# A change to a kernel

A Trainium2 kernel in raw Bass. Each change is traced through the code before it is run; then its result is given, and at the end why.

## The inputs

The reference program's inputs, by name, type and shape:

~~~text
L0_attn_h_t: float32 [16, 512, 256]
L0_attn_W_DQ: float32 [256, 32]
L0_attn_b_DQ: float32 [32]
L0_attn_W_UQ: float32 [32, 1024]
L0_attn_b_UQ: float32 [1024]
L0_attn_W_DKV: float32 [256, 32]
L0_attn_b_DKV: float32 [32]
L0_attn_W_UK: float32 [32, 1024]
L0_attn_b_UK: float32 [1024]
L0_attn_W_UV: float32 [32, 1024]
L0_attn_b_UV: float32 [1024]
L0_attn_W_QR: float32 [32, 256]
L0_attn_b_QR: float32 [256]
L0_attn_W_KR: float32 [256, 32]
L0_attn_b_KR: float32 [32]
L0_attn_W_O: float32 [1024, 256]
L0_attn_b_O: float32 [256]
L0_ffn_W1: float32 [1024, 256]
L0_ffn_b1: float32 [1024]
L0_ffn_W2: float32 [256, 1024]
L0_ffn_b2: float32 [256]
~~~

## The kernel

This version passes the check below. Parts that the changes do not touch are left out, as marked.

~~~python
from contextlib import ExitStack
import concourse.bass as bass
from concourse import mybir
F32 = mybir.dt.float32
F32R = mybir.dt.float32r
ALU = mybir.AluOpType
ACT = mybir.ActivationFunctionType
AX = mybir.AxisListType
P = 128
SLOTS, SEGS = 8, 4
TASKS_A = {(0, 1): "X0", (0, 2): "X1", (0, 3): "K", (1, 2): "Q0", (2, 0): "S", (2, 1): "Q1", (2, 3): "R1",
           (3, 1): "Q2", (4, 1): "Q3", (5, 1): "Q4", (5, 3): "V", (6, 1): "Q5", (6, 3): "R0",
           (7, 1): "Q6", (7, 3): "Q7"}
TASKS_F = {(0, 0): "H0", (0, 2): "H1", (1, 0): "H2", (1, 2): "H3", (2, 0): "H4", (2, 2): "H5", (3, 0): "H6",
           (3, 2): "H7", (4, 1): "O0", (4, 2): "O1", (5, 0): "Y0", (5, 2): "Y1", (6, 0): "Y2", (6, 2): "T0",
           (7, 0): "T1", (7, 2): "Y3"}
class Step:
    def __init__(self, s, nb, parity=None):
        self.s, self.full = s, parity is not None
        self.par = parity if self.full else s % 2
        live = lambda b: self.full or 0 <= b < nb
        self.ln, self.qk, self.sm, self.out, self.ffn = (live(s + d) for d in ((2, 1, 0, -1, -2)))
    def has_a(self, task):
        return self.sm if task == "R1" else self.qk
    def has_f(self, task):
        return self.ffn if task[0] in "HY" else self.out
def layer_kernel(nc, x, W_DQ, b_DQ, W_UQ, b_UQ, W_DKV, b_DKV, W_UK, b_UK, W_UV, b_UV, W_QR, b_QR, W_KR, b_KR,
                 W_O, b_O, W1, b1, W2, b2, out):
    NB, S, D = x.shape
    DC = W_DQ.shape[1]
    DR = W_KR.shape[1]
    H = W_QR.shape[1] // DR
    DK = W_UQ.shape[1] // H
    F = W1.shape[0]
    KD = D // P
    NF = F // P
    NT = S // P
    W = DC + DR
    G = 4
    NG = H // G
    KQ = 3 * DC + 2
    SCALE = float(DK + DR) ** -0.5
    MAGIC = 1.5 * 2.0 ** 23
    EPS = 1e-5
    assert (S, D, DC, DR, DK, H) == (512, 256, 32, 32, 128, SLOTS) and NT == SEGS and F == 1024 and NB % 2 == 0
    ctx = ExitStack()
    with ctx:
        def sb(name, shape, dt=F32):
            return ctx.enter_context(nc.sbuf_tensor(name, shape, dt))
        def sem(name):
            return ctx.enter_context(nc.semaphore(name))
        bank = [ctx.enter_context(nc.psum_tensor(n, [P, 512], F32))
                for n in ("bST0", "bST1", "bMX0", "bMX1", "bU", "bL", "bGA", "bGF")]
        ST, MX, U, L, GA, GF = bank[0:2], bank[2:4], bank[4], bank[5], bank[6], bank[7]
        ident = sb("ident", [P, P])
# ... lines 56 to 62 left out
        AQ = sb("AQ", [KQ, H, 2, W], F32R)
        AC = sb("AC", [KQ, H], F32R)
        M = sb("M", [P, NG, D])
        battn = sb("battn", [P, D])
        b2row = sb("b2row", [P, D])
        b1col = sb("b1col", [P, NF])
        w1T = sb("w1T", [P, KD, F], F32R)
        w2T = sb("w2T", [P, NF, D], F32R)
# ... lines 71 to 75 left out
        KA = [sb(f"KA{i}", [P, S], F32R) for i in range(2)]
        KB = [sb(f"KB{i}", [P, S], F32R) for i in range(2)]
        V = [sb(f"V{i}", [P, NT, DC]) for i in range(2)]
        QA = sb("QA", [P, H, S], F32R)
        QB = sb("QB", [W + G, H, S], F32R)
# ... lines 81 to 84 left out
        E = sb("E", [P, H, NT, S])
# ... lines 86 to 100 left out
        Ef = E[:, :, :, :].rearrange("p h t s -> p (h t s)")
        w1n = Ef[:, 0:2048].rearrange("p (n d) -> p n d", n=NF)
        w2n = Ef[:, 2048:4096].rearrange("p (n f) -> p n f", n=KD)
        wo = Ef[:, 4096:6144].rearrange("p (h n) -> p h n", h=H)
        wuq = Ef[0:DC, 6144:7168]
        wuk = Ef[0:DC, 7168:8192]
        wuv = Ef[0:DC, 8192:9216]
        LQ = Ef[:, 9216:9216 + H * KQ].rearrange("p (h c) -> p h c", h=H)
        RK = Ef[:, 10240:10240 + H * (DC + 1)].rearrange("p (h c) -> p h c", h=H)
        uvT = Ef[:, 10624:10880].rearrange("p (h c) -> p h c", h=H)
        buvb = Ef[:, 11008:12032].rearrange("p (h c) -> p h c", h=H)
        AF = Ef[0:KQ, 12032:12032 + H * (W + 1)].rearrange("p (h c) -> p h c", h=H)
        alr = Ef[0:KQ, 12608:12608 + H * (W + 1)].rearrange("p (h c) -> p h c", h=H)
        brow = Ef[0:H, 15910:15910 + 3 * P].rearrange("h (k p) -> h k p", k=3)
        b1row = Ef[0:H, 13696:13696 + P]
        ones128 = Ef[:, 13312:13440]
        bot = Ef[:, 13440:13696]
        wabs = Ef[:, 13824:15872]
        gsum = Ef[:, 15900:15902]
        gcol = Ef[:, 15902:15904]
        grec = Ef[:, 15904:15906]
        w_at = sem("w_at")
        w_ff = sem("w_ff")
        cst = sem("cst")
        su_pe = sem("su_pe")
        su_dve = sem("su_dve")
        su_act = sem("su_act")
        row_sent = sem("row_sent")
# ... lines 129 to 131 left out
        ga_free = sem("ga_free")
# ... lines 133 to 137 left out
        qh_done = sem("qh_done")
        mx_full = sem("mx_full")
        mx_done = sem("mx_done")
# ... lines 141 to 164 left out
        o_sent = [sem(f"o_sent{i}") for i in range(2)]
        def wait(eng, s, value):
            if isinstance(value, int) and value <= 0:
                return
            eng.wait_ge(s, value)
        N_AT, N_FF = 23, 4
        def a_index(st, task):
            mine = [t for t in TASKS_A.values() if st.has_a(t)].index(task)
            return mine if not st.full and st.s == -1 else st.s * len(TASKS_A) + (len(TASKS_A) - 1) + mine
        def f_index(st, task):
            mine = [t for t in TASKS_F.values() if st.has_f(t)].index(task)
            return mine if not st.full and st.s == 1 else (st.s - 2) * len(TASKS_F) + 4 + mine
        def before(st):
            return Step(st.s - 1, NB, 1 - st.par) if st.full else Step(st.s - 1, NB)
# ... lines 179 to 181 left out
                return (st.s - 3) * len(TASKS_F) + 4 + mine + 1
            p = Step(st.s - 1, NB)
            return f_index(p, task) + 1 if p.has_f(task) else 0
        def steps(eng, body, attention_weights=None, ffn_weights=None):
            body(Step(-2, NB))
            if attention_weights:
                attention_weights()
            body(Step(-1, NB))
            if ffn_weights:
                ffn_weights()
            body(Step(0, NB))
            body(Step(1, NB))
            with eng.Fori(1, NB // 2 - 1) as pair:
                body(Step(pair * 2, NB, 0))
                body(Step(pair * 2 + 1, NB, 1))
            for s in range(NB - 2, NB + 2):
                body(Step(s, NB))
        block = ctx.enter_context(nc.Block())
        @block.sync
        def _(sp):
            def loads(arrived):
                def at(dst, src):
                    with nc.allow_non_contiguous_dma(reason="short bias columns, once"):
                        sp.dma_start(dst, src).then_inc(arrived, 16)
                return at
            at = loads(w_at)
            sp.dma_start(xln[:, :, :], x[0].rearrange("(t p) d -> p t d", p=P)).then_inc(x_in, 16)
            for j, w in enumerate((W_DKV, W_KR, W_DQ)):
                at(wk[:, :, j * DC:(j + 1) * DC], w.rearrange("(k p) c -> p k c", p=P))
            at(wuq, W_UQ)
            at(wuk, W_UK)
            at(wuv, W_UV)
            for j in range(2):
                at(bk[j * W:j * W + DC, :], b_DKV.rearrange("(c a) -> c a", a=1))
                at(bk[j * W + DC:(j + 1) * W, :], b_KR.rearrange("(c a) -> c a", a=1))
            for j in range(3):
                at(bc[j * DC:(j + 1) * DC, :], b_DQ.rearrange("(c a) -> c a", a=1))
                at(AF[j * DC:(j + 1) * DC, :, DC:W], W_QR.rearrange("c (h r) -> c h r", h=H))
            for j in range(2):
                at(AF[3 * DC + j:3 * DC + j + 1, :, DC:W], b_QR.rearrange("(a h r) -> a h r", a=1, h=H))
            for j, b in enumerate((b_UQ, b_UK, b_UV)):
                at(brow[:, j, :], b.rearrange("(h p) -> h p", p=P))
            at(wo, W_O.rearrange("(h p) n -> p h n", p=P))
            at(bot, b_O.rearrange("(a n) -> a n", a=1).broadcast_to([P, D]))
            at = loads(w_ff)
            at(w1n, W1.rearrange("(n p) d -> p n d", p=P))
            at(w2n, W2.rearrange("(n p) f -> p n f", p=P))
            at(b1row, b1.rearrange("(n p) -> n p", p=P))
            at(b2row[:, :], b2.rearrange("(a n) -> a n", a=1).broadcast_to([P, D]))
            sp.wait_ge(su_dve, 9)
            sp.dma_start(AQ[KQ - 1:KQ, :, 0, :].bitcast(F32), alr[KQ - 1:KQ, :, 0:W]).then_inc(row_sent, 16)
            with nc.allow_non_contiguous_dma(reason="eight numbers"):
                sp.dma_start(AC[KQ - 1:KQ, :].bitcast(F32), alr[KQ - 1:KQ, :, W]).then_inc(row_sent, 16)
            def step(st):
                s = st.s
                if st.out:
                    wait(sp, gf_free, f_after_prev(st, "Y3"))
                    b = s - 1
                    sp.dma_start(x2[1 - st.par][:, :, :],
                                 x[bass.ds(b, 1)].rearrange("a (t p) d -> p (a t) d", p=P)).then_inc(xr_in, 16)
                if st.ln and not (not st.full and s == -2):
                    wait(sp, ga_full, a_index(st, "X1") + 1)
                    sp.dma_start(xln[:, :, :],
                                 x[bass.ds(s + 2, 1)].rearrange("a (t p) d -> p (a t) d", p=P)).then_inc(x_in, 16)
                if st.ffn:
                    for t in range(NT):
                        sp.wait_ge(gf_free, f_index(st, f"Y{t}") + 1)
                        sp.dma_start(out[bass.ds(s - 2, 1), t * P:(t + 1) * P, :].rearrange("a p d -> p (a d)"),
                                     ob[:, t % 2, :]).then_inc(o_sent[t % 2], 16)
            steps(sp, step)
            for i in range(2):
                sp.wait_ge(o_sent[i], 8 * NB * NT + 16)
        @block.gpsimd
        def _(pool):
            g = nc.gpsimd
            g.memset(ident[:, :], 0.0).then_inc(cst, 1)
            g.memset(headmask[:, :], 0.0).then_inc(cst, 1)
            pool.wait_ge(cst, 2)
            g.affine_select(out=ident[:, :], in_=ident[:, :], compare_op=ALU.not_equal, fill=1.0, base=0,
                            pattern=[[-1, P]], channel_multiplier=1).then_inc(cst, 1)
            g.affine_select(out=headmask[:, :], in_=headmask[:, :], compare_op=ALU.not_equal, fill=1.0, base=-W,
                            pattern=[[-1, G]], channel_multiplier=1).then_inc(cst, 1)
            g.memset(ones32[:, :], 1.0).then_inc(o_sent[0], 16)
            g.memset(neghalf[:, :], -0.5).then_inc(o_sent[1], 16)
            g.memset(ones128, 1.0).then_inc(cst, 1)
            g.memset(shift[:, :, :].bitcast(F32), 0.0).then_inc(cst, 1)
            pool.wait_ge(cst, 6)
            def step(st):
                s = st.s
                for h in range(SLOTS):
                    if st.out and h == 0:
                        pool.wait_ge(xr_in, s * 16)
                        g.tensor_tensor(x2[1 - st.par][:, :, :], x2[1 - st.par][:, :, :],
                                        battn[:, None, :].broadcast_to([P, NT, D]), ALU.add).then_inc(xb_done, 1)
                    for t in range(SEGS):
                        if st.ln and h == 4 and t == 2:
                            pool.wait_ge(ve_done, s + 3)
                            g.tensor_tensor(rstd[:, 0, :], vareps[:, 0, :], neghalf[:, :], ALU.pow).then_inc(rs_done, 1)
                        if st.out and h == 5 and t == 2:
                            pool.wait_ge(ve2_done, s)
                            g.tensor_tensor(rstd[:, 1, :], vareps[:, 1, :], neghalf[:, :], ALU.pow).then_inc(rs2_done, 1)
                        if st.out and h == 6 and t == 3:
                            pool.wait_ge(yln_done, s)
                            g.tensor_tensor(x2[1 - st.par][:, :, :], x2[1 - st.par][:, :, :],
                                            b2row[:, None, :].broadcast_to([P, NT, D]), ALU.add).then_inc(x2b_done, 1)
                        if st.sm and t >= 1:
                            pool.wait_ge(e_done, s * H * NT + h * NT + t + 1)
                            if t == 1 and h % G == 0:
                                wait(pool, l_full, s * NG + h // G)
                            if t > 1:
                                pool.wait_ge(es_done, s * 3 * H + 3 * h + t - 1)
                            first = E[:, h, 0, :] if t == 1 else esum[:, h % G, :]
                            g.tensor_tensor(esum[:, h % G, :], first, E[:, h, t, :], ALU.add).then_inc(es_done, 1)
                        task = TASKS_F.get((h, t), "")
                        if st.ffn and st.sm and task.startswith("H"):
                            f = int(task[1])
                            pool.wait_ge(hh_done, (s - 2) * NF + f + 1)
                            g.tensor_tensor(hl[:, f, :], hf, hh[:, f, :], ALU.subtract).then_inc(hl_done, 1)
            steps(pool, step)
        @block.scalar
        def _(act):
            a = nc.scalar
            def ffn_weights():
                act.wait_ge(w_ff, 16 * N_FF)
                for j in range(2):
                    if j:
                        act.wait_ge(su_act, 1)
                    a.activation(wabs, Ef[:, 2048 * j:2048 * (j + 1)], ACT.Abs,
                                 accum_out=gsum[:, j:j + 1]).then_inc(su_act, 1)
            def step(st):
                s = st.s
                for h in range(SLOTS):
                    for t in range(SEGS):
                        if st.sm:
                            n = s * H * NT + h * NT + t
                            if t == 0:
                                wait(act, pv_full, (s - 1) * NG * NT + (h // G + 1) * NT)
                                wait(act, es_done, (s - 1) * 3 * H + 3 * h + 3)
                            act.wait_ge(st_full, n + 1)
                            a.activation(E[:, h, t, :], ST[t % 2][:, :], ACT.Exp, scale=SCALE).then_inc(e_done, 1)
                        task = TASKS_A.get((h, t), "")
                        if task and st.has_a(task):
                            n = a_index(st, task)
                            act_a_task(st, task, n)
                        task = TASKS_F.get((h, t), "")
                        if task and st.has_f(task):
                            act_f_task(st, task, f_index(st, task))
            def act_a_task(st, task, n):
                kind = task[0]
                b = st.s + 1
                if kind in "XKVR":
                    act.wait_ge(ga_full, n + 1)
                if kind == "X":
                    a.activation(xT[:, int(task[1]), :], GA[:, :], ACT.Copy).then_inc(ga_free, 1)
                elif kind == "K":
                    wait(act, c_done, 2 * b)
                    for j in range(3):
                        q = slice(j * DC, (j + 1) * DC)
# ... lines 340 to 368 left out
            def act_f_task(st, task, n):
                kind = task[0]
                if kind == "T":
                    act.wait_ge(gf_full, n + 1)
                    a.activation(yh[:, int(task[1]), :], GF[:, :], ACT.Copy).then_inc(yh_done, 1)
                elif kind == "H":
                    f = int(task[1])
                    act.wait_ge(gf_full, n + 1)
                    if f:
                        act.wait_ge(hl_done, (st.s - 2) * NF + f)
                    if f == 0:
                        for i in range(2):
                            act.wait_ge(o_sent[i], 8 * NT * (st.s - 2) + 16)
                    a.activation(hf, GF[:, :], ACT.Relu, bias=b1col[:, f:f + 1]).then_inc(gf_free, 1)
            steps(act, step, None, ffn_weights)
        @block.vector
        def _(dve):
            v = nc.vector
            done = [0]
            def su(ins):
                done[0] += 1
                ins.then_inc(su_dve, 1)
            v.memset(cq[3 * DC:KQ, :].bitcast(F32), 1.0)
            for i in range(2):
                v.memset(KB[i][W:W + G, :].bitcast(F32), 1.0)
            def attention_weights():
                dve.wait_ge(cst, 6)
                dve.wait_ge(w_at, 16 * N_AT)
                su(v.tensor_copy(identr[:, :], ident[:, :]))
                dve.wait_ge(su_pe, 1)
                tq = bank[0][:, 0:H * DC].rearrange("p (h c) -> p h c", h=H)
                tk = bank[0][:, H * DC:2 * H * DC].rearrange("p (h c) -> p h c", h=H)
                tv = bank[1][:, 0:H * DC].rearrange("p (h c) -> p h c", h=H)
                tb = bank[1][:, H * DC:H * DC + 3 * H].rearrange("p (k h) -> p k h", k=3)
                for j in range(3):
                    v.tensor_copy(LQ[:, :, j * DC:(j + 1) * DC], tq)
                for j in range(2):
                    v.tensor_copy(LQ[:, :, 3 * DC + j], tb[:, 0, :])
                v.tensor_copy(RK[:, :, 0:DC], tk)
                v.tensor_copy(RK[:, :, DC], tb[:, 1, :])
                v.tensor_copy(uvT, tv)
                su(v.tensor_copy(buvb, tb[:, 2, :, None].broadcast_to([P, H, P])))
                dve.wait_ge(su_pe, 2)
                prod = bank[2][0:KQ, 0:H * (DC + 1)].rearrange("p (h c) -> p h c", h=H)
                su(v.tensor_copy(AF[:, :, 0:DC], prod[:, :, 0:DC]))
                su(v.tensor_copy(AF[:, :, W], prod[:, :, DC]))
                dve.wait_ge(su_dve, 4)
                su(v.tensor_copy(AQ[:, :, 0, :], AF[:, :, 0:W]))
                su(v.tensor_copy(AC[:, :], AF[:, :, W]))
                dve.wait_ge(su_dve, 6)
                v.tensor_tensor(alr[:, :, 0:W], AF[:, :, 0:W], AQ[:, :, 0, :], ALU.subtract)
                su(v.tensor_tensor(alr[:, :, W], AF[:, :, W], AC[:, :], ALU.subtract))
                dve.wait_ge(su_dve, 7)
                lo = slice(2 * DC, 3 * DC)
                su(v.tensor_copy(AQ[lo, :, 0, :], alr[lo, :, 0:W]))
                su(v.tensor_copy(AC[lo, :], alr[lo, :, W]))
                dve.wait_ge(su_pe, 3)
                v.tensor_copy(M[:, 0, :], bank[3][:, 0:D])
                v.tensor_copy(M[:, 1, :], bank[3][:, D:2 * D])
                su(v.tensor_tensor(battn[:, :], bank[4][:, 0:D], bot, ALU.add))
                dve.wait_ge(row_sent, 32)
                su(v.tensor_copy(AQ[:, :, 1, :], AQ[:, :, 0, :]))
            def ffn_weights():
                dve.wait_ge(w_ff, 16 * N_FF)
                dve.wait_ge(su_pe, 4)
                v.tensor_copy(b1col[:, :], bank[5][:, NF:2 * NF])
                su(v.tensor_scalar(gcol, bank[5][:, 0:2], 1.0 / (F * D), EPS, ALU.mult, ALU.add))
                dve.wait_ge(su_dve, 12)
                su(v.reciprocal(grec, gcol))
                dve.wait_ge(su_dve, 13)
                for j in range(2):
                    wj = Ef[:, 2048 * j:2048 * (j + 1)]
                    su(v.tensor_scalar(wj, wj, grec[:, j:j + 1], MAGIC, ALU.mult, ALU.add))
                    dve.wait_ge(su_dve, done[0])
                    su(v.tensor_scalar(wj, wj, -MAGIC, 1.0, ALU.add, ALU.min))
                for i in range(8):
                    dve.wait_ge(su_pe, 5 + i)
                    if i < 4:
                        dst = w1T[:, i // 2, (i % 2) * 512:(i % 2 + 1) * 512]
                    else:
                        dst = w2T[:, 2 * (i - 4):2 * (i - 4) + 2, :].rearrange("p n d -> p (n d)")
                    su(v.tensor_scalar(dst, bank[i][:, :], -1.0, None, ALU.max))
            def shift_group(b, par, gr, before_full):
                dve.wait_ge(mx_done, b * H * NT + (gr + 1) * G * NT)
                wait(dve, mf_done, b * NG + gr)
                c = const[par][:, :, gr * G:(gr + 1) * G].rearrange("p t h -> p h t")
                v.tensor_tensor(mfull[:, :, :], rowmax[:, gr * G:(gr + 1) * G, :], c, ALU.add).then_inc(mf_done, 1)
                dve.wait_ge(mf_done, b * NG + gr + 1)
                wait(dve, ga_full, before_full)
                v.tensor_tensor(shift[:, :, W:W + G].rearrange("p t h -> p h t"), c, mfull[:, :, :],
                                ALU.subtract).then_inc(sh_done, 1)
            def ln_stats(src, which, ready, made, mvd, ved, b):
                ready()
                for t in range(NT):
# ... lines 463 to 523 left out
                                last = v.tensor_scalar(yln[:, i, :], x2[1 - st.par][:, i, :], mv[:, 1, i, 0:1],
                                                       rstd[:, 1, i:i + 1], ALU.subtract, ALU.mult)
                            last.then_inc(yln_done, 1)
            def dve_a_task(st, task, n):
                kind = task[0]
                b, p = st.s + 1, 1 - st.par
                if kind == "K":
                    dve.wait_ge(cf_done, b + 1)
                    v.tensor_copy(cq[0:3 * DC, :], cf).then_inc(c_done, 1)
                    dve.wait_ge(c_done, 2 * b + 1)
                    mid = slice(DC, 2 * DC)
                    v.tensor_tensor(cq[mid, :], cf[mid, :], cq[mid, :], ALU.subtract).then_inc(c_done, 1)
                    dve.wait_ge(ga_free, n + 1)
                    wait(dve, st_full, (b - 1) * H * NT)
                    v.tensor_copy(KA[p][:, :], kf[:, :]).then_inc(k_done, 1)
                    dve.wait_ge(k_done, 2 * b + 1)
                    v.tensor_tensor(KB[p][0:W, :], kf[0:W, :], KA[p][0:W, :], ALU.subtract).then_inc(k_done, 1)
                elif kind == "S":
                    dve.wait_ge(ga_full, n + 1)
                    v.tensor_copy(const[p][:, :, :].rearrange("p t h -> p (t h)"), GA[:, 0:NT * H]).then_inc(ga_free, 1)
                elif kind == "Q":
                    h = int(task[1])
                    dve.wait_ge(qh_done, b * 2 * H + 2 * h + 1)
                    v.tensor_tensor(QA[W:2 * W, h, :], GA[W:2 * W, :], QA[W:2 * W, h, :],
                                    ALU.subtract).then_inc(ga_free, 1)
            def dve_f_task(st, task, n):
# ... lines 550 to 567 left out
                elif kind == "Y":
# ... lines 569 to 572 left out
                    if i == 0:
                        dve.wait_ge(hl_done, (st.s - 1) * NF)
                    if i >= 2:
                        dve.wait_ge(o_sent[i % 2], 8 * NT * (st.s - 2) + 32)
                    v.tensor_tensor(ob[:, i % 2, :], GF[:, 0:D], x2[st.par][:, i, :], ALU.add).then_inc(gf_free, 1)
            steps(dve, step, attention_weights, ffn_weights)
        @block.tensor
        def _(pe):
            mm = nc.tensor.matmul
            tr = nc.tensor.transpose
            def attention_weights():
                pe.wait_ge(cst, 6)
                pe.wait_ge(w_at, 16 * N_AT)
                for j, (w, to) in enumerate(((wuq, bank[0]), (wuk, bank[0]), (wuv, bank[1]))):
                    for h in range(H):
                        c = (j % 2) * H * DC + h * DC
                        tr(to[:, c:c + DC], w[:, h * DK:(h + 1) * DK], ident[0:DC, 0:DC])
                for j in range(3):
                    c = H * DC + j * H
                    last = tr(bank[1][:, c:c + H], brow[:, j, :], ident[0:H, 0:H])
                last.then_inc(su_pe, 1)
                pe.wait_ge(su_dve, 2)
                for h in range(H):
                    last = mm(bank[2][0:KQ, h * (DC + 1):(h + 1) * (DC + 1)], LQ[:, h, :], RK[:, h, :],
                              start=True, stop=True)
                last.then_inc(su_pe, 1)
                for h in range(H):
                    r = (h % G) * DC
                    mm(bank[3][r:r + DC, (h // G) * D:(h // G + 1) * D], uvT[:, h, :], wo[:, h, :],
                       start=True, stop=True)
                for h in range(H):
                    last = mm(bank[4][:, 0:D], buvb[:, h, :], wo[:, h, :], start=(h == 0), stop=(h == H - 1))
                last.then_inc(su_pe, 1)
                pe.wait_ge(su_dve, 11)
            def ffn_weights():
                pe.wait_ge(w_ff, 16 * N_FF)
                pe.wait_ge(su_act, 2)
                mm(bank[5][:, 0:2], ones128, gsum, start=True, stop=True)
                tr(bank[5][:, NF:2 * NF], b1row, ident[0:NF, 0:NF]).then_inc(su_pe, 1)
                pe.wait_ge(mx_done, 6 * NT)
                pe.wait_ge(ga_free, len(TASKS_A) - 1)
                pe.wait_ge(qh_done, 2 * H)
                for i in range(8):
                    if i == 0:
                        pe.wait_ge(su_dve, 15)
                    if i == 4:
                        pe.wait_ge(su_dve, 17)
                    for j in range(4):
                        if i < 4:
                            src = w1n[:, (i % 2) * 4 + j, (i // 2) * P:(i // 2 + 1) * P]
                        else:
                            n = 2 * (i - 4) + j // 2
                            src = w2n[:, j % 2, n * P:(n + 1) * P]
                        last = tr(bank[i][:, j * P:(j + 1) * P], src, ident[:, :])
                    last.then_inc(su_pe, 1)
                pe.wait_ge(su_dve, 25)
            def step(st):
                s = st.s
                for h in range(SLOTS):
                    for t in range(SEGS):
                        tok = slice(t * P, (t + 1) * P)
                        if st.sm:
                            n = s * H * NT + h * NT + t
                            if (h, t) == (0, 0):
                                pe.wait_ge(ga_free, a_index(before(st), "R0") + 1)
                            if (h, t) == (G, 0):
                                pe.wait_ge(ga_free, a_index(st, "R1") + 1)
                            wait(pe, e_done, n - 1)
                            mm(ST[t % 2][:, :], KA[st.par][:, tok], QA[:, h, :], start=True, stop=False)
                            mm(ST[t % 2][:, :], KB[st.par][0:W + G, tok], QB[:, h, :], start=False,
                               stop=True).then_inc(st_full, 1)
                        task = TASKS_A.get((h, t), "")
                        if task and st.has_a(task):
                            pe_a_task(st, task, a_index(st, task))
                        if (h >= 2 and st.qk) or (h < 2 and st.sm):
                            b, head, p = (s + 1, h - 2, 1 - st.par) if h >= 2 else (s, h + 6, st.par)
                            if t == 0:
                                src = st if h >= 2 else before(st)
                                pe.wait_ge(ga_free, a_index(src, f"Q{head}") + 1)
                            wait(pe, mx_done, b * H * NT + head * NT + t - 1)
                            mm(MX[t % 2][:, :], QA[:, head, tok], KA[p][:, :], start=True, stop=True).then_inc(mx_full, 1)
                        task = TASKS_F.get((h, t), "")
                        if task and st.has_f(task):
                            pe_f_task(st, task, f_index(st, task))
                        if t == 1 and ((h < G and st.out) or (h >= G and st.sm)):
                            b, gr, p = (s - 1, 1, 1 - st.par) if h < G else (s, 0, st.par)
                            i = h % G
                            if i == 0:
                                pe.wait_ge(e_done, (b * H + (gr + 1) * G) * NT)
                                wait(pe, un_done, b * NG + gr)
                            for j in range(G):
                                r = slice(j * DC, (j + 1) * DC)
                                last = mm(U[r, :], V[p][:, i, :], E[:, gr * G + j, i, :], start=(i == 0),
                                          stop=(i == NT - 1))
                            last.then_inc(pv_full, 1)
                        if t == 2 and ((h == 0 and st.out) or (h == G and st.sm)):
                            b, gr = (s - 1, 1) if h == 0 else (s, 0)
                            pe.wait_ge(es_done, (b * H + (gr + 1) * G) * 3)
                            wait(pe, rec_done, (b * NG + gr) * 4)
                            for j in range(G):
                                r = slice(j * DC, (j + 1) * DC)
                                last = mm(L[r, :], ones32[:, :], esum[:, j, :], start=True, stop=True)
                            last.then_inc(l_full, 1)
            def pe_a_task(st, task, n):
                kind = task[0]
                b, p = st.s + 1, 1 - st.par
                wait(pe, ga_free, n)
                tasks = [t for t in TASKS_A.values() if st.has_a(t)]
                came = tasks[tasks.index(task) - 1]
                if task == tasks[0]:
                    wait(pe, qh_done, b * 2 * H)
                elif came[0] == "Q":
                    pe.wait_ge(qh_done, b * 2 * H + 2 * int(came[1]) + 2)
                if kind == "X":
                    if task == "X0":
                        pe.wait_ge(xln_done, b + 1)
                    for t in range(NT):
                        last = tr(GA[:, t * P:(t + 1) * P], xln[:, t, int(task[1]) * P:(int(task[1]) + 1) * P], ident[:, :])
                elif kind == "K":
                    for k in range(KD):
                        last = mm(GA[0:W + DC, :], wk[:, k, :], xT[:, k, :], start=(k == 0), stop=(k == KD - 1))
                elif kind == "Q":
                    if task == "Q0":
                        pe.wait_ge(c_done, 2 * b + 2)
                    last = mm(GA[:, :], AQ[:, int(task[1]), :, :].rearrange("k a c -> k (a c)"), cq[0:KQ, :], start=True, stop=True)
                elif kind == "S":
                    for t in range(NT):
                        last = mm(GA[:, t * H:(t + 1) * H], cq[0:KQ, t * P:(t + 1) * P], AC[:, :], start=True, stop=True)
                elif kind == "V":
                    for t in range(NT):
                        last = mm(GA[:, t * DC:(t + 1) * DC], kf[0:DC, t * P:(t + 1) * P], ident[0:DC, 0:DC],
                                  start=True, stop=True)
                elif kind == "R":
                    gr = int(task[1])
                    pe.wait_ge(sh_done, (st.s if gr else b) * NG + gr + 1)
                    for t in range(NT):
                        last = mm(GA[0:W + G, t * P:(t + 1) * P], shift[:, t, :], identr[:, :], start=True, stop=True)
                last.then_inc(ga_full, 1)
            def pe_f_task(st, task, n):
# ... lines 712 to 731 left out
                elif kind == "Y":
                    q = slice(i * P, (i + 1) * P)
                    if i == 0:
                        pe.wait_ge(hl_done, (st.s - 1) * NF)
                    for f in range(NF):
                        mm(GF[:, 0:D], hh[:, f, q], w2T[:, f, :], start=(f == 0), stop=False)
                        last = mm(GF[:, 0:D], hl[:, f, q], w2T[:, f, :], start=False, stop=(f == NF - 1))
                last.then_inc(gf_full, 1)
            steps(pe, step, attention_weights, ffn_weights)
_INS = ["L0_attn_h_t", "L0_attn_W_DQ", "L0_attn_b_DQ", "L0_attn_W_UQ", "L0_attn_b_UQ", "L0_attn_W_DKV",
        "L0_attn_b_DKV", "L0_attn_W_UK", "L0_attn_b_UK", "L0_attn_W_UV", "L0_attn_b_UV", "L0_attn_W_QR",
        "L0_attn_b_QR", "L0_attn_W_KR", "L0_attn_b_KR", "L0_attn_W_O", "L0_attn_b_O", "L0_ffn_W1", "L0_ffn_b1",
        "L0_ffn_W2", "L0_ffn_b2"]
def kernel(**inputs):
# ... lines 746 to 751 left out
    for name in _INS:
        a = _np.ascontiguousarray(inputs[name])
        arrays[f"in_{name}"] = a
        args.append(nc.dram_tensor(f"in_{name}", a.shape, _mybir.dt.from_np(a.dtype), kind="ExternalInput").ap())
    shape = inputs["L0_attn_h_t"].shape
    args.append(nc.dram_tensor("out_0", shape, F32, kind="ExternalOutput").ap())
# ... lines 758 to 761 left out
~~~

## The check

Each version is built for the chip and then run in the instruction-level simulator with its race detector on. The run must end, and the outputs must be finite and agree with the reference within bounds. A version can fail by a data race, a semaphore race, a deadlock, NaN or inf, wrong values, a read of memory that it has not written, or a refusal by the build. The simulator fills memory that was never written with NaN and refuses most reads of bytes that still belong to an earlier tile.

## Change 1, to the kernel above

~~~diff
--- before.py
+++ after.py
@@ -119,7 +119,17 @@
         gsum = Ef[:, 15900:15902]
         gcol = Ef[:, 15902:15904]
         grec = Ef[:, 15904:15906]
-        w_at = sem("w_at")
+        negmagic = Ef[:, 15906:15907]
+        tq = bank[0][:, 0:H * DC].rearrange("p (h c) -> p h c", h=H)
+        tk = bank[1][:, 0:H * DC].rearrange("p (h c) -> p h c", h=H)
+        tb = [bank[j][:, H * DC:H * DC + H] for j in range(2)]
+        tv = L[:, 0:H * DC].rearrange("p (h c) -> p h c", h=H)
+        tbv = L[:, H * DC:H * DC + H]
+        TURN = (U, L, ST[0], ST[1], GF, U, L, ST[0])
+        w_qk = sem("w_qk")
+        w_qr = sem("w_qr")
+        w_x = sem("w_x")
+        w_o = sem("w_o")
         w_ff = sem("w_ff")
         cst = sem("cst")
         su_pe = sem("su_pe")
@@ -167,7 +177,7 @@
             if isinstance(value, int) and value <= 0:
                 return
             eng.wait_ge(s, value)
-        N_AT, N_FF = 23, 4
+        N_QK, N_QR, N_X, N_FF, N_O = 4, 5, 10, 4, 4
         def a_index(st, task):
             mine = [t for t in TASKS_A.values() if st.has_a(t)].index(task)
             return mine if not st.full and st.s == -1 else st.s * len(TASKS_A) + (len(TASKS_A) - 1) + mine
@@ -182,13 +192,11 @@
                 return (st.s - 3) * len(TASKS_F) + 4 + mine + 1
             p = Step(st.s - 1, NB)
             return f_index(p, task) + 1 if p.has_f(task) else 0
-        def steps(eng, body, attention_weights=None, ffn_weights=None):
+        def steps(eng, body, q_weights=None):
             body(Step(-2, NB))
-            if attention_weights:
-                attention_weights()
+            if q_weights:
+                q_weights()
             body(Step(-1, NB))
-            if ffn_weights:
-                ffn_weights()
             body(Step(0, NB))
             body(Step(1, NB))
             with eng.Fori(1, NB // 2 - 1) as pair:
@@ -204,34 +212,39 @@
                     with nc.allow_non_contiguous_dma(reason="short bias columns, once"):
                         sp.dma_start(dst, src).then_inc(arrived, 16)
                 return at
-            at = loads(w_at)
             sp.dma_start(xln[:, :, :], x[0].rearrange("(t p) d -> p t d", p=P)).then_inc(x_in, 16)
+            at = loads(w_qk)
+            at(wuq, W_UQ)
+            at(wuk, W_UK)
+            for j, b in enumerate((b_UQ, b_UK)):
+                at(brow[:, j, :], b.rearrange("(h p) -> h p", p=P))
+            at = loads(w_qr)
+            for j in range(3):
+                at(AF[j * DC:(j + 1) * DC, :, DC:W], W_QR.rearrange("c (h r) -> c h r", h=H))
+            for j in range(2):
+                at(AF[3 * DC + j:3 * DC + j + 1, :, DC:W], b_QR.rearrange("(a h r) -> a h r", a=1, h=H))
+            at = loads(w_x)
             for j, w in enumerate((W_DKV, W_KR, W_DQ)):
                 at(wk[:, :, j * DC:(j + 1) * DC], w.rearrange("(k p) c -> p k c", p=P))
-            at(wuq, W_UQ)
-            at(wuk, W_UK)
-            at(wuv, W_UV)
             for j in range(2):
                 at(bk[j * W:j * W + DC, :], b_DKV.rearrange("(c a) -> c a", a=1))
                 at(bk[j * W + DC:(j + 1) * W, :], b_KR.rearrange("(c a) -> c a", a=1))
             for j in range(3):
                 at(bc[j * DC:(j + 1) * DC, :], b_DQ.rearrange("(c a) -> c a", a=1))
-                at(AF[j * DC:(j + 1) * DC, :, DC:W], W_QR.rearrange("c (h r) -> c h r", h=H))
-            for j in range(2):
-                at(AF[3 * DC + j:3 * DC + j + 1, :, DC:W], b_QR.rearrange("(a h r) -> a h r", a=1, h=H))
-            for j, b in enumerate((b_UQ, b_UK, b_UV)):
-                at(brow[:, j, :], b.rearrange("(h p) -> h p", p=P))
-            at(wo, W_O.rearrange("(h p) n -> p h n", p=P))
-            at(bot, b_O.rearrange("(a n) -> a n", a=1).broadcast_to([P, D]))
+            sp.wait_ge(su_dve, 9)
+            sp.dma_start(AQ[KQ - 1:KQ, :, 0, :].bitcast(F32), alr[KQ - 1:KQ, :, 0:W]).then_inc(row_sent, 16)
+            with nc.allow_non_contiguous_dma(reason="eight numbers"):
+                sp.dma_start(AC[KQ - 1:KQ, :].bitcast(F32), alr[KQ - 1:KQ, :, W]).then_inc(row_sent, 16)
             at = loads(w_ff)
             at(w1n, W1.rearrange("(n p) d -> p n d", p=P))
             at(w2n, W2.rearrange("(n p) f -> p n f", p=P))
             at(b1row, b1.rearrange("(n p) -> n p", p=P))
             at(b2row[:, :], b2.rearrange("(a n) -> a n", a=1).broadcast_to([P, D]))
-            sp.wait_ge(su_dve, 9)
-            sp.dma_start(AQ[KQ - 1:KQ, :, 0, :].bitcast(F32), alr[KQ - 1:KQ, :, 0:W]).then_inc(row_sent, 16)
-            with nc.allow_non_contiguous_dma(reason="eight numbers"):
-                sp.dma_start(AC[KQ - 1:KQ, :].bitcast(F32), alr[KQ - 1:KQ, :, W]).then_inc(row_sent, 16)
+            at = loads(w_o)
+            at(wuv, W_UV)
+            at(brow[:, 2, :], b_UV.rearrange("(h p) -> h p", p=P))
+            at(wo, W_O.rearrange("(h p) n -> p h n", p=P))
+            at(bot, b_O.rearrange("(a n) -> a n", a=1).broadcast_to([P, D]))
             def step(st):
                 s = st.s
                 if st.out:
@@ -264,8 +277,9 @@
             g.memset(ones32[:, :], 1.0).then_inc(o_sent[0], 16)
             g.memset(neghalf[:, :], -0.5).then_inc(o_sent[1], 16)
             g.memset(ones128, 1.0).then_inc(cst, 1)
+            g.memset(negmagic, -MAGIC).then_inc(cst, 1)
             g.memset(shift[:, :, :].bitcast(F32), 0.0).then_inc(cst, 1)
-            pool.wait_ge(cst, 6)
+            pool.wait_ge(cst, 7)
             def step(st):
                 s = st.s
                 for h in range(SLOTS):
@@ -301,13 +315,34 @@
         @block.scalar
         def _(act):
             a = nc.scalar
-            def ffn_weights():
+            def q_weights():
+                act.wait_ge(su_pe, 1)
+                a.activation(RK[:, :, 0:DC], tk, ACT.Copy)
+                a.activation(RK[:, :, DC], tb[1], ACT.Copy).then_inc(su_act, 1)
+            def abs_sum(j):
                 act.wait_ge(w_ff, 16 * N_FF)
-                for j in range(2):
-                    if j:
-                        act.wait_ge(su_act, 1)
-                    a.activation(wabs, Ef[:, 2048 * j:2048 * (j + 1)], ACT.Abs,
-                                 accum_out=gsum[:, j:j + 1]).then_inc(su_act, 1)
+                act.wait_ge(su_act, 2 * j + 1)
+                a.activation(wabs, Ef[:, 2048 * j:2048 * (j + 1)], ACT.Abs,
+                             accum_out=gsum[:, j:j + 1]).then_inc(su_act, 1)
+            def other_weights(h):
+                if h == 1:
+                    abs_sum(0)
+                if h == 2:
+                    act.wait_ge(su_pe, 3)
+                    a.activation(uvT, tv, ACT.Copy)
+                    a.activation(buvb, tbv[:, :, None].broadcast_to([P, H, P]), ACT.Copy).then_inc(su_act, 1)
+                    abs_sum(1)
+                if h == 4:
+                    act.wait_ge(su_pe, 5)
+                    a.activation(M[:, :, :].rearrange("p g d -> p (g d)"), ST[0][:, :], ACT.Copy).then_inc(su_act, 1)
+                if h in (5, 6):
+                    for i in range(4 * (h - 5), 4 * (h - 4)):
+                        act.wait_ge(su_pe, 6 + i)
+                        if i < 4:
+                            dst = w1T[:, i // 2, (i % 2) * 512:(i % 2 + 1) * 512]
+                        else:
+                            dst = w2T[:, 2 * (i - 4):2 * (i - 4) + 2, :].rearrange("p n d -> p (n d)")
+                        a.activation(dst, TURN[i][:, :], ACT.Identity, bias=negmagic).then_inc(su_act, 1)
             def step(st):
                 s = st.s
                 for h in range(SLOTS):
@@ -326,6 +361,8 @@
                         task = TASKS_F.get((h, t), "")
                         if task and st.has_f(task):
                             act_f_task(st, task, f_index(st, task))
+                    if not st.full and s == -1:
+                        other_weights(h)
             def act_a_task(st, task, n):
                 kind = task[0]
                 b = st.s + 1
@@ -380,7 +417,7 @@
                         for i in range(2):
                             act.wait_ge(o_sent[i], 8 * NT * (st.s - 2) + 16)
                     a.activation(hf, GF[:, :], ACT.Relu, bias=b1col[:, f:f + 1]).then_inc(gf_free, 1)
-            steps(act, step, None, ffn_weights)
+            steps(act, step, q_weights)
         @block.vector
         def _(dve):
             v = nc.vector
@@ -391,23 +428,16 @@
             v.memset(cq[3 * DC:KQ, :].bitcast(F32), 1.0)
             for i in range(2):
                 v.memset(KB[i][W:W + G, :].bitcast(F32), 1.0)
-            def attention_weights():
-                dve.wait_ge(cst, 6)
-                dve.wait_ge(w_at, 16 * N_AT)
+            def q_weights():
+                dve.wait_ge(cst, 7)
                 su(v.tensor_copy(identr[:, :], ident[:, :]))
                 dve.wait_ge(su_pe, 1)
-                tq = bank[0][:, 0:H * DC].rearrange("p (h c) -> p h c", h=H)
-                tk = bank[0][:, H * DC:2 * H * DC].rearrange("p (h c) -> p h c", h=H)
-                tv = bank[1][:, 0:H * DC].rearrange("p (h c) -> p h c", h=H)
-                tb = bank[1][:, H * DC:H * DC + 3 * H].rearrange("p (k h) -> p k h", k=3)
                 for j in range(3):
                     v.tensor_copy(LQ[:, :, j * DC:(j + 1) * DC], tq)
                 for j in range(2):
-                    v.tensor_copy(LQ[:, :, 3 * DC + j], tb[:, 0, :])
-                v.tensor_copy(RK[:, :, 0:DC], tk)
-                v.tensor_copy(RK[:, :, DC], tb[:, 1, :])
-                v.tensor_copy(uvT, tv)
-                su(v.tensor_copy(buvb, tb[:, 2, :, None].broadcast_to([P, H, P])))
+                    last = v.tensor_copy(LQ[:, :, 3 * DC + j], tb[0])
+                su(last)
+                dve.wait_ge(w_qr, 16 * N_QR)
                 dve.wait_ge(su_pe, 2)
                 prod = bank[2][0:KQ, 0:H * (DC + 1)].rearrange("p (h c) -> p h c", h=H)
                 su(v.tensor_copy(AF[:, :, 0:DC], prod[:, :, 0:DC]))
@@ -422,32 +452,26 @@
                 lo = slice(2 * DC, 3 * DC)
                 su(v.tensor_copy(AQ[lo, :, 0, :], alr[lo, :, 0:W]))
                 su(v.tensor_copy(AC[lo, :], alr[lo, :, W]))
-                dve.wait_ge(su_pe, 3)
-                v.tensor_copy(M[:, 0, :], bank[3][:, 0:D])
-                v.tensor_copy(M[:, 1, :], bank[3][:, D:2 * D])
-                su(v.tensor_tensor(battn[:, :], bank[4][:, 0:D], bot, ALU.add))
                 dve.wait_ge(row_sent, 32)
                 su(v.tensor_copy(AQ[:, :, 1, :], AQ[:, :, 0, :]))
-            def ffn_weights():
-                dve.wait_ge(w_ff, 16 * N_FF)
-                dve.wait_ge(su_pe, 4)
-                v.tensor_copy(b1col[:, :], bank[5][:, NF:2 * NF])
-                su(v.tensor_scalar(gcol, bank[5][:, 0:2], 1.0 / (F * D), EPS, ALU.mult, ALU.add))
-                dve.wait_ge(su_dve, 12)
-                su(v.reciprocal(grec, gcol))
-                dve.wait_ge(su_dve, 13)
-                for j in range(2):
-                    wj = Ef[:, 2048 * j:2048 * (j + 1)]
-                    su(v.tensor_scalar(wj, wj, grec[:, j:j + 1], MAGIC, ALU.mult, ALU.add))
-                    dve.wait_ge(su_dve, done[0])
-                    su(v.tensor_scalar(wj, wj, -MAGIC, 1.0, ALU.add, ALU.min))
-                for i in range(8):
-                    dve.wait_ge(su_pe, 5 + i)
-                    if i < 4:
-                        dst = w1T[:, i // 2, (i % 2) * 512:(i % 2 + 1) * 512]
-                    else:
-                        dst = w2T[:, 2 * (i - 4):2 * (i - 4) + 2, :].rearrange("p n d -> p (n d)")
-                    su(v.tensor_scalar(dst, bank[i][:, :], -1.0, None, ALU.max))
+            def clip(j):
+                wj = Ef[:, 2048 * j:2048 * (j + 1)]
+                su(v.tensor_scalar(wj, wj, grec[:, j:j + 1], -1.0, ALU.mult, ALU.max))
+                dve.wait_ge(su_dve, done[0])
+                su(v.tensor_scalar(wj, wj, 1.0, MAGIC, ALU.min, ALU.add))
+            def other_weights(h):
+                if h == 3:
+                    dve.wait_ge(su_pe, 4)
+                    v.tensor_copy(b1col[:, :], GF[:, NF:2 * NF])
+                    su(v.tensor_scalar(gcol, GF[:, 0:2], 1.0 / (F * D), EPS, ALU.mult, ALU.add))
+                    dve.wait_ge(su_dve, 11)
+                    su(v.reciprocal(grec, gcol))
+                    dve.wait_ge(su_pe, 5)
+                    su(v.tensor_tensor(battn[:, :], ST[1][:, 0:D], bot, ALU.add))
+                    dve.wait_ge(su_dve, 12)
+                    clip(0)
+                if h == 4:
+                    clip(1)
             def shift_group(b, par, gr, before_full):
                 dve.wait_ge(mx_done, b * H * NT + (gr + 1) * G * NT)
                 wait(dve, mf_done, b * NG + gr)
@@ -524,6 +548,8 @@
                                 last = v.tensor_scalar(yln[:, i, :], x2[1 - st.par][:, i, :], mv[:, 1, i, 0:1],
                                                        rstd[:, 1, i:i + 1], ALU.subtract, ALU.mult)
                             last.then_inc(yln_done, 1)
+                    if not st.full and s == -1:
+                        other_weights(h)
             def dve_a_task(st, task, n):
                 kind = task[0]
                 b, p = st.s + 1, 1 - st.par
@@ -575,57 +601,58 @@
                     if i >= 2:
                         dve.wait_ge(o_sent[i % 2], 8 * NT * (st.s - 2) + 32)
                     v.tensor_tensor(ob[:, i % 2, :], GF[:, 0:D], x2[st.par][:, i, :], ALU.add).then_inc(gf_free, 1)
-            steps(dve, step, attention_weights, ffn_weights)
+            steps(dve, step, q_weights)
         @block.tensor
         def _(pe):
             mm = nc.tensor.matmul
             tr = nc.tensor.transpose
-            def attention_weights():
-                pe.wait_ge(cst, 6)
-                pe.wait_ge(w_at, 16 * N_AT)
-                for j, (w, to) in enumerate(((wuq, bank[0]), (wuk, bank[0]), (wuv, bank[1]))):
+            def q_weights():
+                pe.wait_ge(cst, 7)
+                pe.wait_ge(w_qk, 16 * N_QK)
+                for w, to in ((wuq, tq), (wuk, tk)):
                     for h in range(H):
-                        c = (j % 2) * H * DC + h * DC
-                        tr(to[:, c:c + DC], w[:, h * DK:(h + 1) * DK], ident[0:DC, 0:DC])
-                for j in range(3):
-                    c = H * DC + j * H
-                    last = tr(bank[1][:, c:c + H], brow[:, j, :], ident[0:H, 0:H])
+                        tr(to[:, h, :], w[:, h * DK:(h + 1) * DK], ident[0:DC, 0:DC])
+                for j in range(2):
+                    last = tr(tb[j], brow[:, j, :], ident[0:H, 0:H])
                 last.then_inc(su_pe, 1)
                 pe.wait_ge(su_dve, 2)
+                pe.wait_ge(su_act, 1)
                 for h in range(H):
                     last = mm(bank[2][0:KQ, h * (DC + 1):(h + 1) * (DC + 1)], LQ[:, h, :], RK[:, h, :],
                               start=True, stop=True)
                 last.then_inc(su_pe, 1)
-                for h in range(H):
-                    r = (h % G) * DC
-                    mm(bank[3][r:r + DC, (h // G) * D:(h // G + 1) * D], uvT[:, h, :], wo[:, h, :],
-                       start=True, stop=True)
-                for h in range(H):
-                    last = mm(bank[4][:, 0:D], buvb[:, h, :], wo[:, h, :], start=(h == 0), stop=(h == H - 1))
-                last.then_inc(su_pe, 1)
-                pe.wait_ge(su_dve, 11)
-            def ffn_weights():
-                pe.wait_ge(w_ff, 16 * N_FF)
-                pe.wait_ge(su_act, 2)
-                mm(bank[5][:, 0:2], ones128, gsum, start=True, stop=True)
-                tr(bank[5][:, NF:2 * NF], b1row, ident[0:NF, 0:NF]).then_inc(su_pe, 1)
-                pe.wait_ge(mx_done, 6 * NT)
-                pe.wait_ge(ga_free, len(TASKS_A) - 1)
-                pe.wait_ge(qh_done, 2 * H)
-                for i in range(8):
-                    if i == 0:
-                        pe.wait_ge(su_dve, 15)
-                    if i == 4:
-                        pe.wait_ge(su_dve, 17)
-                    for j in range(4):
-                        if i < 4:
-                            src = w1n[:, (i % 2) * 4 + j, (i // 2) * P:(i // 2 + 1) * P]
-                        else:
-                            n = 2 * (i - 4) + j // 2
-                            src = w2n[:, j % 2, n * P:(n + 1) * P]
-                        last = tr(bank[i][:, j * P:(j + 1) * P], src, ident[:, :])
+            def other_weights(h):
+                if h == 1:
+                    pe.wait_ge(w_o, 16 * N_O)
+                    for i in range(H):
+                        tr(tv[:, i, :], wuv[:, i * DK:(i + 1) * DK], ident[0:DC, 0:DC])
+                    tr(tbv, brow[:, 2, :], ident[0:H, 0:H]).then_inc(su_pe, 1)
+                if h == 3:
+                    pe.wait_ge(w_ff, 16 * N_FF)
+                    pe.wait_ge(su_act, 4)
+                    mm(GF[:, 0:2], ones128, gsum, start=True, stop=True)
+                    tr(GF[:, NF:2 * NF], b1row, ident[0:NF, 0:NF]).then_inc(su_pe, 1)
+                    for i in range(H):
+                        r = (i % G) * DC
+                        mm(ST[0][r:r + DC, (i // G) * D:(i // G + 1) * D], uvT[:, i, :], wo[:, i, :],
+                           start=True, stop=True)
+                    for i in range(H):
+                        last = mm(ST[1][:, 0:D], buvb[:, i, :], wo[:, i, :], start=(i == 0), stop=(i == H - 1))
                     last.then_inc(su_pe, 1)
-                pe.wait_ge(su_dve, 25)
+                if h in (5, 6):
+                    for i in range(4 * (h - 5), 4 * (h - 4)):
+                        pe.wait_ge(su_dve, 15 if i < 4 else 17)
+                        pe.wait_ge(su_act, 5 if i < 4 else 2 + i)
+                        for j in range(4):
+                            if i < 4:
+                                src = w1n[:, (i % 2) * 4 + j, (i // 2) * P:(i // 2 + 1) * P]
+                            else:
+                                n = 2 * (i - 4) + j // 2
+                                src = w2n[:, j % 2, n * P:(n + 1) * P]
+                            last = tr(TURN[i][:, j * P:(j + 1) * P], src, ident[:, :])
+                        last.then_inc(su_pe, 1)
+                if h == 7:
+                    pe.wait_ge(su_act, 13)
             def step(st):
                 s = st.s
                 for h in range(SLOTS):
@@ -673,6 +700,8 @@
                                 r = slice(j * DC, (j + 1) * DC)
                                 last = mm(L[r, :], ones32[:, :], esum[:, j, :], start=True, stop=True)
                             last.then_inc(l_full, 1)
+                    if not st.full and s == -1:
+                        other_weights(h)
             def pe_a_task(st, task, n):
                 kind = task[0]
                 b, p = st.s + 1, 1 - st.par
@@ -689,11 +718,15 @@
                     for t in range(NT):
                         last = tr(GA[:, t * P:(t + 1) * P], xln[:, t, int(task[1]) * P:(int(task[1]) + 1) * P], ident[:, :])
                 elif kind == "K":
+                    if not st.full and st.s == -1:
+                        pe.wait_ge(w_x, 16 * N_X)
                     for k in range(KD):
                         last = mm(GA[0:W + DC, :], wk[:, k, :], xT[:, k, :], start=(k == 0), stop=(k == KD - 1))
                 elif kind == "Q":
                     if task == "Q0":
                         pe.wait_ge(c_done, 2 * b + 2)
+                        if not st.full and st.s == -1:
+                            pe.wait_ge(su_dve, 10)
                     last = mm(GA[:, :], AQ[:, int(task[1]), :, :].rearrange("k a c -> k (a c)"), cq[0:KQ, :], start=True, stop=True)
                 elif kind == "S":
                     for t in range(NT):
@@ -737,7 +770,7 @@
                         mm(GF[:, 0:D], hh[:, f, q], w2T[:, f, :], start=(f == 0), stop=False)
                         last = mm(GF[:, 0:D], hl[:, f, q], w2T[:, f, :], start=False, stop=(f == NF - 1))
                 last.then_inc(gf_full, 1)
-            steps(pe, step, attention_weights, ffn_weights)
+            steps(pe, step, q_weights)
 _INS = ["L0_attn_h_t", "L0_attn_W_DQ", "L0_attn_b_DQ", "L0_attn_W_UQ", "L0_attn_b_UQ", "L0_attn_W_DKV",
         "L0_attn_b_DKV", "L0_attn_W_UK", "L0_attn_b_UK", "L0_attn_W_UV", "L0_attn_b_UV", "L0_attn_W_QR",
         "L0_attn_b_QR", "L0_attn_W_KR", "L0_attn_b_KR", "L0_attn_W_O", "L0_attn_b_O", "L0_ffn_W1", "L0_ffn_b1",
~~~

### Trace

1. Hunks in order.
- Names: `negmagic` = Ef column 15906. `tq` and `tb[0]` lie in bank 0, `tk` and `tb[1]` in bank 1, `tv` and `tbv` in L. `TURN` lists eight bank uses. `w_at` becomes `w_qk`, `w_qr`, `w_x`, `w_o`.
- Counts 4, 5, 10, 4, 4; `steps` keeps one hook, `q_weights`, after step -2.
- sync: loads reordered, row copies moved before `w_ff` and `w_o`.
- gpsimd: memset of `negmagic`, `cst` now 7.
- scalar: `q_weights`, `abs_sum`, `other_weights(h)` in step -1; copies of RK, uvT, buvb, M, w1T, w2T.
- vector: `q_weights` shorter; `clip`; `other_weights` at h 3 and 4.
- tensor: `q_weights`; `other_weights` at h 1, 3, 5, 6, 7; new waits in K and Q0. The waits on `mx_done`, `ga_free` and `qh_done` before the eight turns are gone.

2. DMA counts. `w_qk`: W_UQ, W_UK, two bias rows = 4. `w_qr`: 3 + 2 = 5. `w_x`: 3 + 4 + 3 = 10. `w_ff`: 4. `w_o`: wuv, brow row 2, wo, bot = 4. Each wait asks for the full 16 per DMA. The Trainium skill states on its DMA page that only the full increment means that the data has landed, and every wait is for the whole group, so no partial count is trusted.

3. Can sync stall on `sp.wait_ge(su_dve, 9)`? Vector reaches 9 from `cst`, `su_pe` 1 and 2, and `w_qr`; tensor needs `w_qk` and `su_act` 1. All those loads are issued before the wait. `w_x` is too. Nothing before 9 needs `w_ff` or `w_o`. No cycle.

4. `su_dve` by hand: identr 1, LQ 2, AF 3 and 4, AQ 5, AC 6, alr 7, AQ lo 8, AC lo 9, second AQ copy 10. Then gcol 11, grec 12, battn 13, clip(0) 14 and 15, clip(1) 16 and 17. The old waits 4, 6, 7 keep their meaning. `wait_ge(su_dve, 11)` precedes the reciprocal, 12 precedes the first read of `grec`, and `done[0]` is 14 and 16 between the two halves of `clip`. Tensor's 15 and 17 are the ends of the two clips. They agree.

5. `su_act`: RK 1, abs_sum(0) 2, buvb 3, abs_sum(1) 4, M 5, turns 6 to 13. `abs_sum` waits 1 and 3, so the second write of `wabs` follows the first. Tensor waits 4 before using gsum, uvT and buvb. `su_pe`: 1, 2, tv 3, GF 4, battn product 5, turns 6 to 13; scalar waits 3, 5, 6+i and vector 4, 5. They agree.

6. Is any first reader ahead of its load? `wk`: K in step -1 waits `w_x` 160. `bk` and `bc`: scalar's K waits `ga_full`, raised after that wait. AQ: Q0 waits `su_dve` 10, which follows `row_sent` 32; AC is read by S at (2,0), later on the same queue. `identr` came at 1. wuv and wo: tensor waits `w_o` at h = 1; bot reaches vector through `su_pe` 5. w1n: scalar waits `w_ff` itself, vector gets it through `su_pe` 4. `negmagic`: tensor waits `cst` 7 and scalar later waits `su_pe` 6. The `cst` increments are two memsets, two selects, ones128, negmagic and shift: 7.

7. Do Ef regions collide now that loads and uses overlap? wo ends at 6144, wuv is 8192 to 9216, LQ 9216 to 10000, RK 10240 to 10504, uvT 10624 to 10880, buvb 11008 to 12032, AF to 12552, alr 12608 to 13128, ones128 13312, bot 13440, b1row 13696, wabs 13824 to 15872, gsum 15900, gcol 15902, grec 15904, negmagic 15906, brow 15910 to 16294. Disjoint, below 16384. In-place clipping of w1n and w2n starts after `su_pe` 4, hence after both absolute sums.

8. PSUM in the first part. Vector reads bank 0, scalar bank 1, tensor then writes bank 2, after `su_dve` 2 and `su_act` 1. The page on PSUM says that different engines on one bank and quadrant collide, reads included; splitting tq and tk over banks avoids exactly that. The next write of bank 2 is an MX matmul from h = 2, after Q0 waited `su_dve` 10; its last setup read was 4.

9. PSUM in step -1. L is written at h = 1, read by scalar before 3. At h = 3 GF receives the sum and the b1 transpose, ST0 the M product, ST1 the battn product, after `su_act` 4; the old reads of ST0 and ST1 ended at `su_dve` 2 and `su_act` 1. Step -1 has `sm` false, so no score matmul uses ST. In GF the transpose into columns 8 to 15 may clear written-bits of columns 0 and 1, but their single matmul is finished and bits, not data, are cleared. ST0's eight products each start and stop alone, so none adds to cleared partials.

10. The eight turns. i = 0 to 3 go to U, L, ST0, ST1 after `su_dve` 15 and `su_act` 5: L's read ended at 3, ST0's at 5, ST1's at `su_dve` 13. i = 4 to GF, read until 11 on vector. i = 5 reuses U, whose copy i = 0 raised 6; the wait is 7. i = 6 reuses L: copy raised 7, wait 8. i = 7 reuses ST0: copy raised 8, wait 9. The removed waits guarded MX and GA, which `TURN` does not name. At h = 7 tensor waits 13, so step 0 and the later steps write ST, U, L, GF only after all copies.

11. Could the interleaving deadlock? Scalar at the end of h = 2 needs tensor at the end of h = 1. Tensor at the end of h = 3 needs scalar at the end of h = 2. Vector at the end of h = 3 needs tensor at the end of h = 3. Does tensor up to h = 3 need vector work placed after h = 3? MX at (3,3) needs `mx_done` 6. The vector slot for the maxima is left out (step is partly left out). In the old order tensor waited `mx_done` 24 before releasing vector's ffn hook after step -1, so vector finishes all 24 maxima in its step -1; PE makes those 24 in slots (2,0) to (7,3), which leaves little room for a lag. The printed lines show no cycle. Later, tensor at h = 5 needs scalar's h = 4 and vector's h = 3; at h = 6 scalar's h = 5 and vector's h = 4; at h = 7 scalar's h = 6. All point backward.

12. Do the values survive? Old: round by MAGIC, then min, then max. New: max, min, add MAGIC, transpose, subtract. Clipping to -1 and 1 commutes with rounding. Transposed values are 12582911, 12582912 or 12582913, exact in fp32, and `Identity` with bias -MAGIC gives exactly -1, 0 or 1. The scalar page gives a single-rounding affine. `Copy` could not carry the bias; `Identity` is used here.

13. Operand rules. Scalar reads PSUM and writes SBUF: RK, uvT, buvb with a step-0 read, M as 512 columns, w1T and w2T in fp32r; all shapes match. gpsimd touches only SBUF. `tensor_scalar` takes a pointer and an immediate. Nothing illegal stands out.

14. Is E overwritten too soon in step 0? The first Exp waits `st_full` 1, raised by tensor after its `su_act` 13 wait and all transposes. Pool reads battn in step 1, after `e_done` waits that descend from tensor's `su_dve` 17. Ordered.

15. Weighing: no fault found. The riskiest access is the reuse of U, L and ST0 in turns 5 to 7, closed by `pe.wait_ge(su_act, 5 if i < 4 else 2 + i)`. The remaining doubt is the unprinted vector slot order of step 11. The forecast is a pass.

Verdict before the run: it passes the check (chance of passing: 86 in 100).

### Result

The version passed the check.

## Why change 1 passed

A near version failed with a data race:

~~~text
RaceCondition: Single-core race (core 0)
READ(E) without proper synchronization with prior op WRITE(E) which is DVE instruction #51, but this READ is only synchronized with DVE instructions through #50.
Prior Instruction I-2509 : DVE Reciprocal wait:S[su_dve]>=11 out=[dt.float32@E_set+15904:[[16384, 128], [1, 2]]] in=[dt.float32@E_set+15902:[[16384, 128], [1, 2]]]  update:S[su_dve]++1
[cut]
~~~

From that version to this one:

~~~diff
--- before.py
+++ after.py
@@ -469,4 +469,5 @@
                     dve.wait_ge(su_pe, 5)
                     su(v.tensor_tensor(battn[:, :], ST[1][:, 0:D], bot, ALU.add))
+                    dve.wait_ge(su_dve, 12)
                     clip(0)
                 if h == 4:
~~~

The easy break is the vector engine's own hand-off through `grec`. `su(v.reciprocal(grec, gcol))` brings `su_dve` to 12, and `clip(0)` then reads `grec[:, j:j + 1]` as a per-partition scalar. Program order on the vector engine does not count as synchronization here. `dve.wait_ge(su_dve, 12)` supplies it.

The near version differs only by that line. Its message names the prior write as the `DVE Reciprocal` with `wait:S[su_dve]>=11`, output at column 15904, which is `grec`. The read is synchronized only through #50, likely the `gcol` instruction covered by wait 11. The reading instruction is cut, but `clip(0)` is likely. The `battn` add raises 13, but no wait for 12 or 13 came before `clip(0)`; `su_pe` 5 comes from tensor work that does not wait for the reciprocal.

The rule comes from the message. The Trainium skill's VectorE page agrees that the DRAIN does not make a same-engine read-after-write safe, yet it measured that one intervening DVE op removes the stale read. The `battn` add is such an op, so harm from the near version on a chip is unclear and not run.

The other hand-offs also hold: the `clip` halves wait on `done[0]`, as the two halves did in the old code, and the bank turns wait on `su_act` 5 for `i < 4` and on `2 + i` after that.

The trace in hindsight. The forecast was right. Step 4 decided it: gcol 11, grec 12, battn 13, with "12 precedes the first read of `grec`". It counted the wait without saying why the same engine needs it, and step 15 ranked the reuse of U, L and ST0 as riskier.

One step is false. Step 11 says tensor waited for 24 maxima "before releasing vector's ffn hook". In the old code `su_pe` 4, which opens that hook's arithmetic, is raised before `pe.wait_ge(mx_done, 6 * NT)`; the wait gates `su_pe` 5 and later. Its inference survives, since the hook also needs `su_pe` 5.

Step 11 rested on left-out vector slots; the run settles that doubt, with no deadlock in the simulator.

To carry over. When setup code on the vector engine is regrouped, check that each per-partition scalar made by one instruction is covered by a wait or an explicit drain before a later instruction on that engine reads it, even with other work between.
